# A change to a kernel

A Trainium2 kernel in Tile. Each change is traced through the code before it is run; then its result is given, and at the end why.

## The inputs

From the reference program:

~~~python
kernel_name = 'mk_cond_seq_d1_seqx_r2_8b4419'
_drawn_inputs = setup_inputs
def setup_inputs(seed: int=0):
    np.random.seed(seed)
    _w = jnp.asarray
    def _rec_inputs():
        import jax
        import jax.numpy as jnp
        _rk = jax.random.key(seed)
        x = -0.0003929 + 0.9999 * jax.random.normal(jax.random.fold_in(_rk, 1), (4, 1024, 512), jnp.float32)
        _lenS = 1024 - jax.random.randint(jax.random.fold_in(_rk, 7), (4,), 0, max(1, 1024 // 4) + 1, jnp.int32)
        _lenS2 = 1024 - jax.random.randint(jax.random.fold_in(_rk, 8), (4,), 0, max(1, 1024 // 4) + 1, jnp.int32)
        cond_256 = -0.0209273 + 1.04763 * jax.random.normal(jax.random.fold_in(_rk, 11), (4, 128), jnp.float32)
        return (x, cond_256)
    x, cond_256 = _rec_inputs()
    def _L0_cond_setup():
        import jax, jax.numpy as jnp
        import numpy as np
        EPS = 1e-06
        def act_quant(x):
            scale = 127.0 / jnp.clip(jnp.max(jnp.abs(x), axis=-1, keepdims=True), 1e-05, None)
            return jnp.clip(jnp.round(x * scale), -128.0, 127.0) / scale
        def weight_quant(w):
            scale = 1.0 / jnp.clip(jnp.mean(jnp.abs(w)), 1e-05, None)
            return jnp.clip(jnp.round(w * scale), -1.0, 1.0) / scale
        key = jax.random.key(seed)
        k0, k1, k2, k3, k4 = jax.random.split(key, 5)
        B, S, D, FF, C = (4, 2048, 512, 2048, 128)
        return {'x': jax.random.normal(k0, (B, S, D), jnp.float32), 'cond': jax.random.normal(k1, (B, C), jnp.float32), 'norm_w': jax.random.normal(k2, (D, C), jnp.float32) * 0.02, 'up_w': jax.random.normal(k3, (2 * FF, D), jnp.float32) * 0.02, 'down_w': jax.random.normal(k4, (D, FF), jnp.float32) * 0.02}
    _L0_cond_all = _L0_cond_setup()
    _L0_cond_in = {k: v for k, v in _L0_cond_all.items() if k in ('norm_w', 'up_w', 'down_w')}
    del _L0_cond_all
    return {'x': x, 'cond_256': cond_256, 'L0_cond_norm_w': _L0_cond_in['norm_w'], 'L0_cond_up_w': _L0_cond_in['up_w'], 'L0_cond_down_w': _L0_cond_in['down_w']}
def setup_inputs(seed=0):
    import zlib
    import numpy as np
    out = dict(_drawn_inputs(seed))
    spreads = {}
    factors = {}
    for name, (base, spread) in spreads.items():
        noise = np.random.default_rng([zlib.crc32(name.encode()), seed]).standard_normal(out[name].shape)
        drawn = base * np.exp(spread * noise) if base else spread * noise
        out[name] = jnp.asarray(drawn.astype(out[name].dtype))
    for name, factor in factors.items():
        out[name] = (out[name] * factor).astype(out[name].dtype)
    return out
~~~

## The kernel

This version passes the check below. Parts that the changes do not touch are left out, as marked.

~~~python
from contextlib import ExitStack
import concourse.bass as bass
import concourse.tile as tile
from concourse import bass_isa, mybir
from concourse.masks import make_identity
from concourse._compat import with_exitstack
# ... lines 7 to 12 stand in the diff
AX = mybir.AxisListType
PSUM = bass.MemoryType.PSUM
P = 128
EXPONENT = 0x7F800000
MAGIC = 1.5 * 2.0**23
EPS = 1e-6
W_UP = 2.0**12
X_UP = 2.0**8
# ... lines 21 to 26 stand in the diff
    tc: tile.TileContext,
    x: bass.AP,
    cond: bass.AP,
    norm_w: bass.AP,
    up_w: bass.AP,
    down_w: bass.AP,
    out: bass.AP,
):
    nc = tc.nc
    PE, ACT, DVE, POOL, SP = nc.tensor, nc.scalar, nc.vector, nc.gpsimd, nc.sync
    B, S, D = x.shape
    C = cond.shape[1]
    FF = down_w.shape[1]
    TOK = 512
    HALF = D // 2
    NA = TOK // P
    NK = D // P
    NJ = FF // P
    xf = x.flatten_outer_dims()
    of = out.flatten_outer_dims()
    xv = xf.rearrange("(b h a r) d -> b a r h d", b=B, h=2, a=NA)
    cpool = ctx.enter_context(tc.tile_pool(name="const", bufs=1))
    sm = ctx.enter_context(tc.tile_pool(name="small", bufs=2))
    wpool = ctx.enter_context(tc.tile_pool(name="work", bufs=2))
    psum = ctx.enter_context(tc.tile_pool(name="psum", bufs=2, space=PSUM))
    ident = cpool.tile([P, P], F32, name="ident")
    neghalf = cpool.tile([P, 4], F32, name="neghalf")
    DVE.memset(neghalf, -0.5)
    one = cpool.tile([P, 1], F32, name="one")
    DVE.memset(one, 1.0)
    ones = one.to_broadcast([P, P])
    R = cpool.tile([P, 2, NA * 2048], F32, name="R")
# ... lines 59 to 65 stand in the diff
    DVE.memset(col[:, 0:1], 0.0)
    for n in (1, 2, 4, 8, 16):
        DVE.tensor_scalar(col[:, n : 2 * n], col[:, :n], float(n), None, ALU.add)
    DVE.transpose(row, col)
    DVE.memset(ident, 0.0)
    for n in range(0, P, 32):
        c = slice(n, n + 32)
        DVE.tensor_tensor(ident[c, c], row[c], col[c], ALU.is_equal)
    warm = H[:, 9, 0].bitcast(F16)[:, :TOK]
    DVE.memset(warm, 0.0)
    am_dram = tc.dram_tile([B, 2 * TOK], F32, name="am_dram")
    rows_dram = tc.dram_tile([B, D], F32, name="rows_dram")
    def t_view(b):
        v = R[:, b % 2].bitcast(F16)[:, : NA * C_ALL * 2 * HALF]
# ... lines 80 to 86 stand in the diff
    XP = XP.rearrange("p (l k t) -> p l k t", l=2, k=NK)
    S_more = R[:, 0, 4096 : 4096 + 7 * HALF].bitcast(F16).rearrange(
        "p (c w f) -> p c w f", c=7, w=2
    )
    A21 = R[:, 0, 6144 : 6144 + 768].bitcast(F16).rearrange("p (n w f) -> p n w f", n=3, w=2)
    def s_tile(g):
        if g >= NJ:
            return SXY[:, (g + 1) % 2]
        return S_more if g % 3 == 2 else SXY[:, g % 3]
    def h_slots(g, n=1):
        s = g % NSLOT
        return H[:, s : s + n]
# ... lines 99 to 101 left out
    def bank(tag, bufs, shape=None, name=None):
        return psum.tile(shape or [P, TOK], F32, name=name or tag, tag=tag, bufs=bufs)
    def po_bank(name, shape=None):
        return bank("po", 3, shape, name)
    scT = cpool.tile([P, NK, B], F32, name="scT")
    dx = cpool.tile([P, B], F32, name="dx")
    ux = cpool.tile([P, B], F32, name="ux")
    nw = R[:, 1, 0:512].rearrange("p (k c) -> p k c", k=NK)
    cb = R[:, 1, 512:1024].rearrange("p (b c) -> p b c", b=B)
    dots = R[:, 1, 1024 : 1024 + C]
    junk = R[:, 1, 2048:4096].rearrange("p (n d) -> p n d", d=D)
# ... lines 113 to 116 left out
    def cond_first_row():
        pc = bank("B", 1, name="pc")
        PE.matmul(pc[:, :C], ones[:1, :], cn, start=True, stop=True)
        return pc
    def cond_scale(b, rows):
        for k in range(NK):
            DVE.scalar_tensor_tensor(
                dots, nw[:, k], 1.0, rows[:, :C], ALU.mult, ALU.mult, accum_out=scT[:, k, b : b + 1]
            )
    def cond_scale_rest():
        n = B - 1
        v = H[:, 9:11].rearrange("p s h t -> p (s h t)")[:, : n * NK * C]
        v = v.rearrange("p (b k c) -> p b k c", b=n, k=NK)
        s = cb[:, 1:].rearrange("p b (o c) -> p b o c", o=1).to_broadcast([P, n, NK, C])
        w = nw.rearrange("p (o k) c -> p o k c", o=1).to_broadcast([P, n, NK, C])
        DVE.tensor_tensor(v, w, s, ALU.mult)
# ... lines 133 to 169 left out
        SP.dma_start(out=sc, in_=rows_dram[b].partition_broadcast(P))
# ... lines 171 to 210 left out
    def w_turn(j, banks=None, ts=(1, 0)):
# ... lines 212 to 222 left out
    def w_high(j, ts=(1, 0)):
        gate, a21, a22 = a_parts(j)
        g, v = (p.rearrange("p (n f) -> p n f", n=2) for p in pw[j])
        if 1 in ts:
            ACT.copy(gate[:, :, 0], g)
        if 0 in ts:
            ACT.copy(a21[:, 0], v[:, 0])
            ACT.copy(a22[:, 0], v[:, 1])
    def w_low(j, ts=(1, 0)):
        gate, a21, a22 = a_parts(j)
        g, v = (p.rearrange("p (n f) -> p n f", n=2) for p in pw[j])
        if 1 in ts:
            DVE.tensor_tensor(gate[:, :, 1], g, gate[:, :, 0], ALU.subtract)
        if 0 in ts:
            DVE.tensor_tensor(a21[:, 1], v[:, 0], a21[:, 0], ALU.subtract)
            DVE.tensor_tensor(a22[:, 1], v[:, 1], a22[:, 0], ALU.subtract)
    def w_evac(j):
        for n in range(2):
            ACT.copy(wf(j)[:, 2 * n : 2 * n + 2].rearrange("p n f -> p (n f)"), pw[j][n])
    def s_sums(j):
        a11, a12, a21, a22 = (wf(j)[:, n] for n in range(4))
        POOL.tensor_tensor(sf[:, 0], a21, a22, ALU.add)
        POOL.tensor_tensor(sf[:, 2], a11, a21, ALU.subtract)
        POOL.tensor_tensor(sf[:, 1], sf[:, 0], a11, ALU.subtract)
        POOL.tensor_tensor(sf[:, 3], a12, sf[:, 1], ALU.subtract)
    def s_parts(j):
        s = s_tile(j)
        return (s[:, 2:5], sf[:, 0:3]), (s[:, 6:7], sf[:, 3:4])
    def s_high(j):
        for s, f in s_parts(j):
            ACT.copy(s[:, :, 0], f)
    def s_low(j, eng):
        for s, f in s_parts(j):
            eng.tensor_tensor(s[:, :, 1], f, s[:, :, 0], ALU.subtract)
    def s_spill(j):
        SP.dma_start(out=s_dram[j], in_=s_tile(j).rearrange("p c w f -> p (c w f)"))
    CUT = 5 * 2 * HALF
    def s_load_x(g):
        s = s_tile(g)[:, 0:5].rearrange("p c w f -> p (c w f)")
        SP.dma_start(out=s, in_=s_dram[g % NJ, :, :CUT])
    def s_load_y(g):
        s = s_tile(g)[:, 5:7].rearrange("p c w f -> p (c w f)")
        SP.dma_start(out=s, in_=s_dram[g % NJ, :, CUT:])
    wmean = cpool.tile([P, 1], F32, name="wmean")
    wsc = cpool.tile([P, 1], F32, name="wsc")
    wsum = cpool.tile([P, 2 * NK], F32, name="wsum")
    HF = FF // 2
# ... lines 270 to 277 stand in the diff
        ACT.activation(jk, d_part(n), AF.Abs, accum_out=wsum[:, n : n + 1])
    def d_total():
        part = sm.tile([P, 1], F32, name="wpart", bufs=1)
        DVE.tensor_reduce(part, wsum, AX.X, ALU.add)
        return part
    def d_mean(part):
        pm = po_bank("pmean", [P, 1])
        PE.matmul(pm, ones, part, start=True, stop=True)
        DVE.tensor_scalar(wmean, pm, 1.0 / (D * FF), 1e-5, ALU.mult, ALU.max)
        DVE.reciprocal(wsc, wmean)
    def d_round(n):
# ... lines 289 to 299 stand in the diff
    class Tokens:
        def __init__(self, b, a, at=None, nx_at=None):
            self.b, self.a = b, a
            if at is None:
                self.xn = wpool.tile([P, 2, D], F32, name=f"xn_{b}_{a}", tag="xn", bufs=1)
                self.xt = wpool.tile([P, 4, HALF], F32, name=f"xt_{b}_{a}", tag="xt", bufs=1)
            else:
                v = h_slots(at, 2)
                self.xn = v[:, 0]
                self.xt = v[:, 1].rearrange("p h (n d) -> p (h n) d", n=2)
            self.nx_at = nx_at
        def load(self):
            SP.dma_start(out=self.xn, in_=xv[self.b, self.a])
        def norm(self):
            b, a = self.b, self.a
            jk = self.xt.rearrange("p (h n) d -> p h (n d)", h=2)
            ssq = sm.tile([P, 2], F32, name=f"ssq_{b}_{a}", tag="ssq")
            self.rs = sm.tile([P, 2], F32, name=f"rs_{b}_{a}", tag="rs")
            for h in range(2):
                ACT.activation(
                    jk[:, h], self.xn[:, h], AF.Square, accum_out=ssq[:, h : h + 1]
                )
            rsqrt(ssq, self.rs)
        def scale(self, sc):
            xn, xt = self.xn, self.xt
            for h in range(2):
                if self.b == 1:
                    r = self.rs[:, h : h + 1]
                    DVE.scalar_tensor_tensor(xn[:, h], xn[:, h], r, sc, ALU.mult, ALU.mult)
                    continue
                ACT.activation(xn[:, h], xn[:, h], AF.Copy, scale=self.rs[:, h : h + 1])
                POOL.tensor_tensor(xn[:, h], xn[:, h], sc, ALU.mult)
            if self.b > 1:
                self.sums()
        def sums(self):
            xn, xt = self.xn, self.xt
            b11, b21 = xn[:, 0, :HALF], xn[:, 0, HALF:]
            b12, b22 = xn[:, 1, :HALF], xn[:, 1, HALF:]
            POOL.tensor_tensor(xt[:, 3], b22, b12, ALU.subtract)
            POOL.tensor_tensor(xt[:, 1], b12, b11, ALU.subtract)
            POOL.tensor_tensor(xt[:, 2], xt[:, 3], b11, ALU.add)
            POOL.tensor_tensor(xt[:, 0], b21, xt[:, 2], ALU.subtract)
        def parts(self):
            nx = self.nx
            return [
                (nx[:, 0:2], self.xn[:, 0].rearrange("p (c d) -> p c d", c=2)),
# ... lines 346 to 348 left out
        def high(self):
            if self.nx_at is None:
                self.nx = wpool.tile(
# ... lines 352 to 369 left out
    def product(c, g, ps, start, stop):
        s = s_tile(g)[:, SX[c] if c in SX else 5 + SY[c]]
        s = s.rearrange("p w (k f) -> p w k f", k=2)
        tv = t_view(g // NJ)
        o = ps.rearrange("p (a t) -> p a t", t=P)
        for n, (w, l, k) in enumerate(TERMS):
            PE.matmul(
                o, s[:, w, k, :], tv[:, :, c, l, k, :],
                start=start and n == 0, stop=stop and n == len(TERMS) - 1,
                skip_group_check=True,
            )
    def plain(j, t, h, ps):
        gate, a21, a22 = a_parts(j)
        a = [gate[:, 0], gate[:, 1]] if t else [a21, a22]
# ... lines 384 to 387 left out
        for n, (w, l, k) in enumerate(terms):
            PE.matmul(
# ... lines 390 to 393 left out
    def gains(b):
        sg[b] = sm.tile([P, NJ, 2], F32, name=f"sg_{b}", tag="sg")
        DVE.tensor_scalar(sg[b], sw, dx[:, b : b + 1], None, ALU.mult)
    def gain(g, t):
        return sg[g // NJ][:, g % NJ, t : t + 1]
    def h_half(g, h):
        return h_slots(g)[:, 0, h]
    def nothing():
        pass
    def plain_half(j, h, between=nothing):
        pg = bank(*(("A", 2) if h or j == 1 else ("B", 1)), name=f"pg_{j}_{h}")
        plain(j, 1, h, pg)
        t1 = wpool.tile([P, TOK], F32, name=f"g_{j}_{h}", tag="t1")
        ACT.activation(t1, pg, AF.Gelu, scale=gain(j, 1))
        between()
        pv = bank("E", 2, name=f"pv_{j}_{h}")
        plain(j, 0, h, pv)
        DVE.scalar_tensor_tensor(h_half(j, h), pv, gain(j, 0), t1, ALU.mult, ALU.mult)
    def plain_first(between):
        ps = {1: bank("B", 1, name="pg_0_0"), 0: bank("A", 2, name="pv_0_0")}
        gate, a21, a22 = a_parts(0)
# ... lines 415 to 418 left out
        for n, (t, w, l, k) in enumerate(order):
            if n in between:
                between[n]()
            a = [gate[:, 0], gate[:, 1]] if t else [a21, a22]
            a = a[k // 2].rearrange("p w (k f) -> p w k f", k=2)
            PE.matmul(
                ps[t], a[:, w, k % 2, :], XP[:, l, k, :TOK],
                start=w + l + k == 0, stop=l == 1 and k == NK - 1,
            )
        t1 = wpool.tile([P, TOK], F32, name="g_0_0", tag="t1")
# ... lines 429 to 441 stand in the diff
            product(0, g, cur["A"], True, True)
            pb = bank("B", 1, name=f"B_{g}")
            ACT.copy(pb, cur["A"])
            cur["E"] = bank("E", 2, name=f"E_{g}")
            product(4, g, cur["E"], True, True)
            cur["v"] = wpool.tile([P, TOK], F32, name=f"v_{g}", tag="v")
            ACT.copy(cur["v"], cur["E"])
            if not prev:
                first_value()
            product(1, g, pb, False, True)
            cur["t1"] = wpool.tile([P, TOK], F32, name=f"t1_{g}", tag="t1")
            ACT.activation(cur["t1"], pb, AF.Gelu, scale=gain(g, 1))
        if prev:
            product(3, g - 1, prev["A"], False, True)
            DVE.scalar_tensor_tensor(
                h_half(g - 1, 0), prev["A"], gain(g - 1, 0), prev["t1"], ALU.mult, ALU.mult
            )
        x()
        if up and prev:
            first_value()
        middle()
        y()
        if prev:
            product(2, g - 1, prev["E"], False, True)
            DVE.tensor_tensor(prev["t2"], prev["E"], prev["t2"], ALU.add)
            ACT.activation(prev["t2"], prev["t2"], AF.Gelu, scale=gain(g - 1, 1))
        if up:
            product(6, g, cur["A"], False, True)
            DVE.tensor_tensor(cur["v"], cur["A"], cur["v"], ALU.add)
        if prev:
            DVE.scalar_tensor_tensor(
                h_half(g - 1, 1), prev["v"], gain(g - 1, 0), prev["t2"], ALU.mult, ALU.mult
            )
        late()
        z()
    def pair_max(b, i, h):
        v = h_slots(b * NJ + 2 * i, 2)[:, :, h].rearrange("p j t -> p t j")
# ... lines 479 to 481 left out
        gm = []
        def largest():
            gm.append(wpool.tile([P, TOK], F32, name=f"gm_{b}_{i}_{h}", tag="gm", bufs=1))
            DVE.tensor_reduce(gm[0], v, AX.X, ALU.max, apply_absolute_value=True)
        return [largest, lambda: DVE.tensor_tensor(m, m, gm[0], ALU.max)]
    ready = sm.tile([P, 1], F32, name="ready", bufs=1)
    DVE.memset(ready, 0.0)
    def get_ready():
        POOL.partition_all_reduce(ready, ready, P, bass_isa.ReduceOp.max)
    def am_tile(b):
        return wpool.tile([P, 2 * TOK], F32, name=f"am_{b}", tag="am", bufs=1)
    def token_max(b, h, am):
        c = slice(h * TOK, (h + 1) * TOK)
        POOL.partition_all_reduce(am[:, c], m_view(b, h), P, bass_isa.ReduceOp.max)
    def token_scale(h, am):
        c = slice(h * TOK, (h + 1) * TOK)
        yield 0.5, lambda: DVE.tensor_scalar(
            am[:, c], am[:, c], 1e-5, 1.0 / 127.0, ALU.max, ALU.mult
        )
        def part(n):
            c = slice(n * P, (n + 1) * P)
            return lambda: DVE.reciprocal(am[:, c], am[:, c])
        for n in range(h * NA, (h + 1) * NA):
            yield 0.9, part(n)
    def token_turn(b, am, h0=0, h1=2):
        c = slice(h0 * TOK, h1 * TOK)
        SP.dma_start(out=am_dram[b : b + 1, c], in_=am[0:1, c])
    def token_undo(b, dq, h0=0, h1=2):
        n = slice(h0 * NA, h1 * NA)
        v = am_dram[b : b + 1, h0 * TOK : h1 * TOK].rearrange("o (n p) -> p (o n)", p=P)
        SP.dma_start(out=dq[:, n], in_=v)
        def bring():
            DVE.reciprocal(dq[:, n], dq[:, n])
# ... lines 515 to 534 stand in the diff
    def down_load(b, h, a):
# ... lines 536 to 552 stand in the diff
    DVE.memset(eps, EPS)
    ACT.dma_start(out=cn, in_=cond[0:1])
    SP.dma_start(out=nw, in_=norm_w.rearrange("(k p) c -> p k c", p=P))
    ACT.activation(start_t, one, AF.Sqrt)
    X0 = H[:, 4:8].rearrange("p s h d -> p (s h) d")
    def first_load(n, m=1):
        SP.dma_start(
            out=X0[:, n : n + m],
            in_=xf[n * P : (n + m) * P, :].rearrange("(s p) d -> p s d", p=P),
        )
    ssq0 = sm.tile([P, 8], F32, name="ssq0", bufs=1)
    rs0 = sm.tile([P, 8], F32, name="rs0", bufs=1)
    def first_sum(n, eng=ACT):
        v, j, a = X0[:, n], junk[:, n % 4], ssq0[:, n : n + 1]
        if eng is ACT:
            ACT.activation(j, v, AF.Square, accum_out=a)
        else:
            eng.scalar_tensor_tensor(j, v, 1.0, v, ALU.mult, ALU.mult, accum_out=a)
    def rsqrt_start(t, y):
        z = sm.tile([P, NA], F32, name="newton", bufs=1)
        ACT.activation(z, t, AF.Sqrt, scale=1.0 / D, bias=eps)
        DVE.tensor_scalar(t, t, 1.0 / D, EPS, ALU.mult, ALU.add)
        DVE.reciprocal(y, z)
        DVE.tensor_tensor(z, y, y, ALU.mult)
        DVE.scalar_tensor_tensor(z, z, -0.5, t, ALU.mult, ALU.mult)
        DVE.scalar_tensor_tensor(y, z, 1.5, y, ALU.add, ALU.mult)
    def first_scale(n, eng):
        r = rs0[:, n : n + 1]
        if eng is ACT:
            ACT.activation(X0[:, n], X0[:, n], AF.Copy, scale=r)
        else:
            eng.tensor_scalar(X0[:, n], X0[:, n], r, 1.0, ALU.mult, ALU.mult)
    def first_turn(n, pts):
        for k in range(NK):
            c = (n % NA) * P
            PE.transpose(pts[k][:, c : c + P], X0[:, n, k * P : (k + 1) * P], ident)
    def first_high(h, k, pt):
        c = slice(h * TOK, (h + 1) * TOK)
        ACT.activation(XP[:, 0, k, c], pt, AF.Copy, scale=scT[:, k, 0:1])
    def first_low(h, k, pt, eng=DVE):
        c = slice(h * TOK, (h + 1) * TOK)
        eng.scalar_tensor_tensor(
            XP[:, 1, k, c], pt, scT[:, k, 0:1], XP[:, 0, k, c], ALU.mult, ALU.subtract
        )
    def keep_warm(n):
        pz = bank("A", 2, name="pz")
# ... lines 599 to 655 left out
    PAIRS = {
# ... lines 657 to 660 left out
    def first_batch(j, sc):
# ... lines 662 to 680 left out
        if j == 5:
            part = d_total()
        plain_half(j, 0)
        if j == 3:
            pd = cond_spread(dg, 1, B, "po")
            cond_undo(pd, 1, B)
            cond_rows()
        pairs = PAIRS.get(j, ())
        for i, h in pairs[:2]:
            for f in pair_max(0, i, h):
                f()
        if j + 1 < NJ:
            s_high(j + 1)
            s_low(j + 1, POOL)
            s_spill(j + 1)
        if j + 2 < NJ:
# ... lines 697 to 699 left out
            w_low(j + 2)
        plain_half(j, 1)
        if j == 5:
            d_mean(part)
        for i, h in pairs[2:]:
# ... lines 705 to 710 left out
        for n in D_SUM.get(j, ()):
# ... lines 712 to 722 left out
    def second_slot():
        w_turn(1)
        w_high(1)
        w_low(1, (1,))
        w_range(2)
        w_gain(2)
        w_scale(2)
        w_low(1, (0,))
# ... lines 731 to 738 stand in the diff
        first_scale(7, DVE)
    def other_half():
        ptx = [po_bank(f"ptx_1_{k}") for k in range(3)] + [bank("A", 2, name="ptx_1_3")]
        for n in range(NA, 2 * NA):
# ... lines 743 to 746 left out
    def s_all(j):
        s_high(j)
        s_low(j, POOL)
# ... lines 750 to 772 left out
    mx = cond_largest(1, B)
# ... lines 774 to 782 left out
    w_low(3)
    pm = cond_over(mx, 1, B, "po")
# ... lines 785 to 790 left out
    dg = cond_range(pm, 1, B)
# ... lines 792 to 799 left out
    w_low(4)
# ... lines 801 to 808 left out
            cond_bring(1, sc)
        first_batch(j, sc if j >= 5 else None)
    PIECES = [
        (0, 0), (0, 1), (1, 0), (1, 1), (2, 0), (3, 0), (4, 0), (5, 0), (6, 0), (2, 1), (7, 0),
# ... lines 813 to 821 stand in the diff
            self.items = []
        def add(self, slot, cost, f, due=None):
            self.items.append((slot, cost, f, due))
        def run(self, now, budget):
            n = 0
            while n < len(self.items):
                slot, cost, f, due = self.items[n]
                assert due is None or now <= due, (now, due)
                if slot > now or (cost > budget and due != now):
                    n += 1
                    if slot <= now:
                        break
                    continue
                del self.items[n]
                budget -= cost
                f(now)
            return budget
    AFTER = {"x": "y", "y": "z"}
    def after(now, n=1):
        j, p = now
        for _ in range(n):
            j, p = (j, AFTER[p]) if p in AFTER else (j + 1, "x")
        return j, p
    def add_pair(dve, act, b, i, h, at, then=None):
        steps = pair_max(b, i, h)
        for n, f in enumerate(steps):
# ... lines 848 to 851 left out
            dve.add(at, 1.25 if n == 0 else 0.72, go)
    def add_pieces(dve, act, b, s, pieces, at):
        for i, h in pieces:
            slot = min(2 * i + 2, 6 if h == 0 else 8)
            def go(now, i=i, h=h, slot=slot):
                quant_scale(b, i, h, s)
                if (i, h) in BY_VECTOR:
                    quant_round(b, i, h)
                else:
                    act.add(after(now), 1.05, lambda now: quant_up(b, i, h), (slot, "y"))
# ... lines 862 to 867 stand in the diff
        gains(b)
        am = am_tile(b - 1)
        dq = state[b - 1] = sm.tile([P, 2 * NA], F32, name=f"dq_{b}", tag="dq")
        last_pair = NJ // 2 - 1
# ... lines 872 to 876 left out
        for h in range(2):
            for cost, f in token_scale(h, am):
                dve.add((1, "x"), cost, lambda now, f=f: f())
        add_pieces(dve, act, b - 1, am, PIECES, (2, "x"))
        for i in range(NJ // 2 - 1):
# ... lines 882 to 887 stand in the diff
            steps[1, "z"] = [(bring, (0.4, 0))]
            p0 = b * NJ + 12
            plan = [
                (None, p0, ((6, "z"), (7, "x"), (7, "y"), (9, "y"), (10, "x"), (10, "z"))),
                (p0 + 4, None, ((9, "y"), (10, "x"), (10, "y"), (11, "y"), (12, "x"), (12, "x"))),
                (None, None, ((10, "y"), (11, "x"), (11, "y"), (13, "x"), (13, "y"), (13, "z"))),
                (p0 + 2, p0 + 4, ((9, "z"), (12, "x"), (12, "y"), (14, "x"), (14, "y"), (14, "z"))),
            ]
            for a, (at, nx_at, places) in enumerate(plan):
                def make(a=a, at=at, nx_at=nx_at, b=b):
                    toks[a] = Tokens(b + 1, a, at, nx_at)
# ... lines 899 to 905 left out
                    lambda a=a: toks[a].turn(),
                ]
                costs = ((0, 0), (0, 1.6), (0, 1.5), (0, 2.1), (2.6, 0), (0, 0))
                for place, f, c in zip(places, fs, costs):
# ... lines 910 to 942 stand in the diff
                bring_dq = token_undo(b - 1, dq)
            if j == 6:
                bring_dq()
            if j == NJ - 1:
# ... lines 947 to 953 stand in the diff
                s_load_y(g + 1)
        assert not act.items and not dve.items, (b, dve.items, act.items)
    b = B - 1
# ... lines 957 to 989 stand in the diff
            yield f
        for i in range(NJ // 2):
            yield lambda i=i: quant_scale(b, i, h, am)
            if i % 3 == 2:
# ... lines 994 to 998 left out
                yield rounds
    XR = R[:, (b - 1) % 2, 0 : 2 * NA * D].rearrange("p (n d) -> p n d", d=D)
    def last_loads():
        for n in range(2 * NA):
# ... lines 1003 to 1036 stand in the diff
        for f in work:
            f()
# ... lines 1039 to 1050 stand in the diff
def kernel(**inputs):
    import numpy as _np
    import concourse.bacc as _bacc
    import concourse.tile as _tile
# ... lines 1055 to 1058 left out
    for name in _INS:
        a = _np.ascontiguousarray(inputs[name])
        arrays[f"in_{name}_dram"] = a
        args.append(nc.dram_tensor(f"in_{name}_dram", a.shape, _mybir.dt.from_np(a.dtype), kind="ExternalInput").ap())
    for i, (shape, dtype) in enumerate(_OUTS):
        dt = _mybir.dt.from_np(_np.dtype(dtype))
        args.append(nc.dram_tensor(f"out_{i}_dram", shape, dt, kind="ExternalOutput").ap())
# ... lines 1066 to 1070 left out
~~~

## The check

Each version is built for the chip and then run in the instruction-level simulator with its race detector on. The run must end, and the outputs must be finite and agree with the reference within bounds. A version can fail by a data race, a semaphore race, a deadlock, NaN or inf, wrong values, a read of memory that it has not written, or a refusal by the build. The simulator fills memory that was never written with NaN and refuses most reads of bytes that still belong to an earlier tile. Tile gives a tile its slot at its first write; tiles of one tag take their slots in the order in which the code first writes them, while other ready work may be reordered; a deadlock over slots is found when the kernel is built.

## Change 1, to the kernel above

~~~diff
--- before.py
+++ after.py
@@ -7,6 +7,7 @@
 F32 = mybir.dt.float32
 F16 = mybir.dt.float16
 BF16 = mybir.dt.bfloat16
+F8 = mybir.dt.float8e4
 I32 = mybir.dt.int32
 AF = mybir.ActivationFunctionType
 ALU = mybir.AluOpType
@@ -21,6 +22,10 @@
 C_ALL = 7
 SX = {0: 0, 1: 1, 4: 2, 5: 3, 6: 4}
 SY = {3: 0, 2: 1}
+W_AT = {
+    "B11": (0, 0), "B12": (0, 1), "B21": (1, 0), "B22": (1, 1),
+    "T1": (2, 0), "T3": (2, 1), "T2": (3, 0), "T4": (3, 1),
+}
 @with_exitstack
 def glu_quant_kernel(
     ctx: ExitStack,
@@ -59,7 +64,8 @@
     M_AT = NA * C_ALL * HALF
     NSLOT = NJ + 2
     H = cpool.tile([P, NSLOT, 2, TOK], F32, name="H")
-    wd = cpool.tile([P, NJ, D], BF16, name="wd")
+    wd = cpool.tile([P, 2, 4, NJ // 2, P], BF16, name="wd")
+    wd8 = wd.bitcast(F8).rearrange("p c k j (o y) -> p c k j o y", y=2)
     SXY = cpool.tile([P, 2, 7, 2, HALF], F16, name="SXY")
     s_dram = tc.dram_tile([NJ, P, 7 * 2 * HALF], F16, name="s_dram")
     col, row = H[:, 8, 0, :32], H[:, 8, 0, 32:64]
@@ -80,7 +86,7 @@
         return v.rearrange("p (a c l k t) -> p a c l k t", a=NA, c=C_ALL, l=2, k=2)
     def q_view(b):
         v = R[:, b % 2].bitcast(BF16)
-        return v.rearrange("p (h j t) -> p h j t", h=2, j=NJ)
+        return v.rearrange("p (a h j t) -> p a h j t", a=NA, h=2, j=NJ)
     def m_view(b, h):
         return R[:, b % 2, M_AT + TOK * h : M_AT + TOK * (h + 1)]
     XP = R[:, 0, 0:4096].bitcast(F16)
@@ -270,8 +276,10 @@
     ND = 2 * NK
     def d_part(n):
         return R[:, 1, n * HF : (n + 1) * HF]
+    def d_at(n):
+        return n // 4 + 2 * (n % 2), n // 2 % 2, n % 2
     def d_load(n):
-        c, u = n // 2, n % 2
+        c, u, _ = d_at(n)
         SP.dma_start(out=d_part(n), in_=down_w[c * P : (c + 1) * P, u * HF : (u + 1) * HF])
     def d_sum(n):
         jk = wpool.tile([P, HF], BF16, name=f"djk_{n}", tag="gm", bufs=1)
@@ -289,11 +297,23 @@
         dn = d_part(n)
         DVE.tensor_scalar(dn, dn, wsc, 1.0, ALU.mult, ALU.min)
         DVE.tensor_scalar(dn, dn, -1.0, MAGIC, ALU.max, ALU.add)
+    tn = []
     def d_put(n):
-        c, u = n // 2, n % 2
-        tn = wpool.tile([P, HF], BF16, name=f"tn_{n}", tag="gm", bufs=1)
-        ACT.activation(tn, d_part(n), AF.Copy, bias=-MAGIC)
-        SP.dma_start_transpose(wd[:, u * NJ // 2 : (u + 1) * NJ // 2, c * P : (c + 1) * P], tn)
+        _, u, y = d_at(n)
+        if y == 0:
+            tn.append(wpool.tile([P, HF], BF16, name=f"tn_{n}", tag="v"))
+        t8 = tn[-1].bitcast(F8).rearrange("p (f y) -> p f y", y=2)
+        ACT.activation(t8[:, :, y], d_part(n), AF.Copy, bias=-MAGIC, saturate=False)
+        if y:
+            SP.dma_start_transpose(wd[:, n // 4, u], tn[-1])
+    def w_block(name):
+        k, y = W_AT[name]
+        return wd8[:, :, k, :, :, y]
+    D_SUMS = [("T1", "B12", "B11"), ("T2", "B22", "T1"), ("T3", "B22", "B12"), ("T4", "B21", "T2")]
+    def d_sums(n):
+        o, m, l = (w_block(name) for name in D_SUMS[n])
+        for c in range(2):
+            POOL.tensor_tensor(o[:, c], m[:, c], l[:, c], ALU.subtract, saturate=False)
     def rsqrt(ssq, rs):
         DVE.tensor_scalar(ssq, ssq, 1.0 / D, EPS, ALU.mult, ALU.add)
         POOL.tensor_tensor(rs, ssq, neghalf[:, : rs.shape[-1]], ALU.pow)
@@ -429,13 +449,16 @@
         ACT.activation(t1, ps[1], AF.Gelu, scale=gain(0, 1))
         DVE.scalar_tensor_tensor(h_half(0, 0), ps[0], gain(0, 0), t1, ALU.mult, ALU.mult)
     live = {}
-    def slot(g, x=nothing, y=nothing, z=nothing, middle=nothing, late=nothing):
+    def slot(
+        g, x=nothing, y=nothing, z=nothing, early=nothing, middle=nothing, late=nothing
+    ):
         up = g < B * NJ
         prev = live.pop(g - 1, None)
         def first_value():
             product(5, g, cur["A"], False, True)
             cur["t2"] = wpool.tile([P, TOK], F32, name=f"t2_{g}", tag="t2")
             ACT.copy(cur["t2"], cur["A"])
+        early()
         if up:
             cur = live[g] = {}
             cur["A"] = bank("A", 2, name=f"A_{g}")
@@ -515,20 +538,22 @@
             DVE.tensor_scalar(dq[:, n], dq[:, n], wmean, None, ALU.mult)
         return bring
     def grid_of(b, i, h):
-        return h_slots(b * NJ + 2 * i, 2)[:, :, h], q_view(b)[:, h, 2 * i : 2 * i + 2]
+        return h_slots(b * NJ + 2 * i, 2)[:, :, h], q_view(b)[:, :, h, 2 * i : 2 * i + 2]
+    def by_tile(v):
+        return v.rearrange("p j (a t) -> p a j t", a=NA)
     def quant_scale(b, i, h, s):
         v, _ = grid_of(b, i, h)
         r = s[:, h * TOK : (h + 1) * TOK].rearrange("p (o t) -> p o t", o=1)
         DVE.tensor_tensor(v, v, r.to_broadcast([P, 2, TOK]), ALU.mult)
     def quant_round(b, i, h):
         v, q = grid_of(b, i, h)
-        DVE.tensor_scalar(q, v, MAGIC, MAGIC, ALU.add, ALU.subtract)
+        DVE.tensor_scalar(q, by_tile(v), MAGIC, MAGIC, ALU.add, ALU.subtract)
     def quant_up(b, i, h):
         v, _ = grid_of(b, i, h)
         ACT.activation(v, v, AF.Copy, bias=MAGIC)
     def quant_down(b, i, h):
         v, q = grid_of(b, i, h)
-        ACT.activation(q, v, AF.Copy, bias=-MAGIC)
+        ACT.activation(q, by_tile(v), AF.Copy, bias=-MAGIC)
     def rows_of(b, h, a):
         r = b * S + h * TOK + a * P
         return slice(r, r + P)
@@ -536,17 +561,77 @@
         xr = wpool.tile([P, D], F32, name=f"xr_{b}_{h}_{a}", tag="xr")
         SP.dma_start(out=xr, in_=xf[rows_of(b, h, a), :])
         return xr
-    def down_mm(b, h, a, po, js, c=slice(None)):
+    def down_mm(b, h, a, po, js, y0=0, y1=2):
         q = q_view(b)
+        n = NJ // 2
         for j in js:
             PE.matmul(
-                po, q[:, h, j, a * P : (a + 1) * P], wd[:, j, c],
+                po.rearrange("p (y c o) -> p y c o", c=2, o=P),
+                q[:, a, h, j],
+                wd8[:, :, j // n, j % n, :, y0:y1].rearrange("p c o y -> p y c o"),
                 start=j == 0, stop=j == NJ - 1,
             )
     def down_end(b, h, a, po, xr, dq, c=slice(None), eng=SP):
         n = h * NA + a
         DVE.scalar_tensor_tensor(xr, po, dq[:, n : n + 1], xr, ALU.mult, ALU.add)
         eng.dma_start(out=of[rows_of(b, h, a), c], in_=xr)
+    class Pair:
+        def __init__(self, b, a):
+            self.b, self.a = b, a
+            self.s = {}
+        def part(self, h, u, dt=BF16):
+            v = R[:, self.b % 2].bitcast(dt)
+            v = v.rearrange("p (a h u n) -> p a h u n", a=NA, h=2, u=2)
+            return v[:, self.a, h, u]
+        def sum1(self, place):
+            self.s[1] = place.bitcast(BF16)
+            POOL.tensor_tensor(self.s[1], self.part(1, 0), self.part(1, 1), ALU.add)
+        def sums(self, place2=None, place4=None):
+            a11, a12, a21 = self.part(0, 0), self.part(0, 1), self.part(1, 0)
+            self.s[2] = place2.bitcast(F16) if place2 is not None else self.part(0, 0, F16)
+            self.s[4] = place4.bitcast(F16) if place4 is not None else self.part(0, 1, F16)
+            POOL.tensor_tensor(a21, a11, a21, ALU.subtract)
+            POOL.tensor_tensor(self.s[2], self.s[1], a11, ALU.subtract)
+            POOL.tensor_tensor(self.s[4], a12, self.s[2], ALU.subtract)
+            self.s[3] = a21
+        def product(self, w, name, bank, half, start, stop):
+            w = w.rearrange("p (j t) -> p j t", t=P)
+            t = w_block(name)
+            n = NJ // 2
+            for j in range(n):
+                m, po = t[:, :, j], bank[:, half * HALF : (half + 1) * HALF]
+                po = po.rearrange("p (c o) -> p c o", c=2)
+                if start and j in (0, n - 1):
+                    m = m.rearrange("p (y c) o -> p y c o", y=1).to_broadcast([P, 2, 2, P])
+                    po = bank.rearrange("p (y c o) -> p y c o", y=2, c=2)
+                PE.matmul(
+                    po, w[:, j], m, start=start and j == 0, stop=stop and j == n - 1,
+                    skip_group_check=True,
+                )
+        def first(self, banks):
+            self.banks = k1, _, k3 = banks
+            self.product(self.part(0, 0), "B11", k1, 1, True, True)
+            ACT.copy(k1[:, :HALF], k1[:, HALF:])
+            self.product(self.s[1], "T1", k3, 0, True, True)
+            self.product(self.part(0, 1), "B21", k1, 0, False, True)
+        def second(self):
+            k1, k2, _ = self.banks
+            self.product(self.s[2], "T2", k1, 1, False, True)
+            ACT.copy(k2[:, HALF:], k1[:, HALF:])
+            self.product(self.s[4], "B22", k1, 1, False, True)
+            self.product(self.s[3], "T3", k2, 1, False, True)
+            ACT.copy(k2[:, :HALF], k2[:, HALF:])
+            self.product(self.part(1, 1), "T4", k2, 0, False, True)
+        def end(self, xrs, dq):
+            b, a = self.b, self.a
+            c4 = self.banks[2][:, :HALF]
+            for h in range(2):
+                n, xr = h * NA + a, xrs[h]
+                d = dq[:, n : n + 1]
+                DVE.scalar_tensor_tensor(xr, self.banks[h], d, xr, ALU.mult, ALU.add)
+                v = xr[:, HALF:]
+                DVE.scalar_tensor_tensor(v, c4, d, v, ALU.mult, ALU.add)
+                SP.dma_start(out=of[rows_of(b, h, a), :], in_=xr)
     ctx.enter_context(tc.manual_schedule())
     start_t = sm.tile([P, 1], F32, name="start_t", bufs=1)
     eps = sm.tile([P, 1], F32, name="eps", bufs=1)
@@ -731,8 +816,8 @@
     def third_slot():
         w_turn(2)
         w_high(2)
+        w_low(2)
         w_evac(2)
-        w_low(2)
         first_scale(4, ACT)
         first_scale(5, DVE)
         first_scale(6, ACT)
@@ -813,9 +898,9 @@
         (3, 1), (4, 1), (5, 1), (6, 1), (7, 1),
     ]
     BY_VECTOR = {(0, 0), (0, 1), (1, 0), (4, 0), (6, 0), (7, 0), (7, 1)}
-    DOWN = {7: 1, 8: 1, 9: 1, 10: 1, 11: 2, 12: 2}
+    DOWN = {10: 0, 11: 1, 12: 2, 13: 3}
     SLOT_US = 9.07
-    TILE_US = 3.45
+    PAIR_US = 6.05 - 1.0
     OWN_US = 3.0
     class Filler:
         def __init__(self):
@@ -862,6 +947,17 @@
                     act.add(after(now), 1.05, lambda now: quant_down(b, i, h), (slot, "y"))
             cost = 1.29 + (0.8 if (i, h) in BY_VECTOR else 0)
             dve.add(at, cost, go, (slot, "z" if (i, h) in BY_VECTOR else "x"))
+    def old_places(a):
+        if a == 0:
+            v = wpool.tile([P, 2, D], F32, name="sq_0", tag="xn", bufs=1)
+            u = wpool.tile([P, 4, HALF], F32, name="sr_0", tag="xt", bufs=1)
+            return v[:, 0], v[:, 1], u.rearrange("p n d -> p (n d)")[:, :D]
+        if a == 1:
+            v = wpool.tile([P, C_ALL, 2, HALF], F16, name="sq_1", tag="nx", bufs=1)
+            v = v.rearrange("p c l d -> p (c l d)").bitcast(F32)
+            return [v[:, n * D : (n + 1) * D] for n in range(3)]
+        v = h_slots(B * NJ, 2).rearrange("p s h t -> p (s h) t")
+        return [v[:, n] for n in range(3)]
     state = {}
     for b in range(1, B):
         dve, act = Filler(), Filler()
@@ -882,6 +978,7 @@
             for h in range(2):
                 add_pair(dve, act, b, i, h, (2 * i + 3, "x"))
         steps = {}
+        pairs = {}
         if b + 1 < B:
             sc = cond_load_scale(b + 1)
             bring = lambda b=b, sc=sc: cond_bring(b + 1, sc)
@@ -910,33 +1007,52 @@
                     steps.setdefault(place, []).append((f, c))
         for j in range(NJ):
             g = b * NJ + j
-            downs = [(n // NA, n % NA) for n in range(2 * NA)]
-            done = sum(v for k, v in DOWN.items() if k < j)
-            downs = downs[done : done + DOWN.get(j, 0)] if b + 1 < B else []
-            xrs = [down_load(b - 1, h, a) for h, a in downs]
-            pos = []
-            left = SLOT_US + TILE_US * len(downs) - OWN_US + 0.4
+            down = b + 1 < B and j in DOWN
+            if down:
+                pair, a = pairs[j], DOWN[j]
+                xrs = [down_load(b - 1, h, a) for h in range(2)]
+            left = SLOT_US + PAIR_US * down - OWN_US + 0.4
             mine = {p: [sum(c[e] for _, c in steps.get((j, p), ())) for e in range(2)] for p in "xyz"}
             left -= sum(mine[p][0] for p in "xyz")
-            act_left = {"x": 2.7, "y": 2.2 if downs else 1.1, "z": 0}
+            act_left = {"x": 2.7, "y": 2.2 if down else 1.1, "z": 0}
             def run(p):
                 nonlocal left
                 for f, _ in steps.get((j, p), ()):
                     f()
                 if p == "x":
-                    cap = min(left, 3.9 - mine["x"][0] - (0 if downs else mine["y"][0]))
+                    cap = min(left, 3.9 - mine["x"][0] - (0 if down else mine["y"][0]))
                     left -= cap - dve.run((j, p), cap)
                 elif p == "z":
                     left = dve.run((j, p), left)
                 if p != "z":
                     act.run((j, p), act_left[p] - mine[p][1])
+            def early():
+                if down:
+                    pair.first([po_bank(f"po_{b}_{a}_{n}") for n in range(3)])
+                    pair.sums()
             def middle():
-                for h, a in downs:
-                    pos.append(po_bank(f"po_{b}_{h}_{a}"))
-                    down_mm(b - 1, h, a, pos[-1], range(NJ))
+                if down:
+                    pair.second()
             def late():
-                for (h, a), xr, po in zip(downs, xrs, pos):
-                    down_end(b - 1, h, a, po, xr, dq)
+                if down:
+                    pair.end(xrs, dq)
+                if b == 1 and j + 1 == min(DOWN):
+                    for n in range(3):
+                        PE.matmul(
+                            po_bank(f"po_set_{n}").rearrange("p (a t) -> p a t", t=P),
+                            s_tile(g)[:, 0, 0, :P], t_view(b)[:, :, 0, 0, 0, :],
+                            start=True, stop=True,
+                        )
+                if b + 1 < B and j + 1 in DOWN:
+                    pairs[j + 1] = Pair(b - 1, DOWN[j + 1])
+                    pairs[j + 1].sum1(h_slots(g + 1)[:, 0, 0])
+            if b == 1 and 3 <= j < 3 + len(D_SUMS):
+                d_sums(j - 3)
+            if b + 1 == B and 9 <= j < 12:
+                pairs[j] = Pair(b - 1, j - 9)
+                places = old_places(j - 9)
+                pairs[j].sum1(places[0])
+                pairs[j].sums(*places[1:])
             if j == 4:
                 token_turn(b - 1, am)
             if j == 5:
@@ -947,7 +1063,7 @@
                 get_ready()
             elif b == 1 and j == 0:
                 get_ready()
-            slot(g, lambda: run("x"), lambda: run("y"), lambda: run("z"), middle, late)
+            slot(g, lambda: run("x"), lambda: run("y"), lambda: run("z"), early, middle, late)
             if g + 2 < B * NJ and (g + 2 >= NJ + 2):
                 s_load_x(g + 2)
             if g + 1 < B * NJ and (g + 1 >= NJ + 2):
@@ -957,33 +1073,37 @@
     am = am_tile(b)
     dq = sm.tile([P, 2 * NA], F32, name="dq_end", tag="dq")
     last = NJ // 2 - 1
-    old = [(n // NA, n % NA) for n in range(2 * NA)]
     XO = SXY.rearrange("p s c w f -> p (s c w f)").bitcast(F32)
-    OLD_AT = {2: 1792, 3: 2304, 4: 2816, 5: 0, 6: 512}
+    OLD_AT = {(0, 1): 1792, (1, 1): 2304, (0, 2): 2816, (1, 2): 0, (0, 3): 512}
     old_x = {}
-    def old_load(n):
-        if n in OLD_AT:
-            xr = XO[:, OLD_AT[n] : OLD_AT[n] + D]
-            SP.dma_start(out=xr, in_=xf[rows_of(b - 1, *old[n]), :])
+    def old_load(h, a):
+        if (h, a) in OLD_AT:
+            at = OLD_AT[h, a]
+            xr = XO[:, at : at + D]
+            SP.dma_start(out=xr, in_=xf[rows_of(b - 1, h, a), :])
         else:
-            xr = down_load(b - 1, *old[n])
-        old_x[n] = xr
-    def old_tile(n):
-        h, a = old[n]
-        name = f"po_{b}_{h}_{a}"
-        po = bank({3: "E", 5: "A", 7: "E"}[n], 2, name=name) if n in (3, 5, 7) else po_bank(name)
-        down_mm(b - 1, h, a, po, range(NJ))
-        return lambda: down_end(b - 1, h, a, po, old_x[n], state[b - 1])
-    for n in range(5):
-        old_load(n)
-    ends = [old_tile(0)]
+            xr = down_load(b - 1, h, a)
+        old_x[h, a] = xr
+    old = [pairs[9 + a] for a in range(3)]
+    def old_banks(a):
+        if a % 2 == 0:
+            return [po_bank(f"po_{b}_{a}_{n}") for n in range(3)]
+        return [bank(t, 1 if t == "B" else 2, name=f"po_{b}_{a}_{t}") for t in "BAE"]
+    def old_tile(a):
+        old[a].first(old_banks(a))
+        old[a].second()
+    def old_end(a):
+        old[a].end([old_x[h, a] for h in range(2)], state[b - 1])
+    for at in ((0, 0), (1, 0), (0, 1), (1, 1), (0, 2)):
+        old_load(*at)
+    old_tile(0)
     def half_max(h):
         for f in pair_max(b, last, h):
             f()
         token_max(b, h, am)
     def first_half():
         half_max(0)
-        ends.append(old_tile(1))
+        old_tile(1)
     slot(B * NJ, x=first_half, z=lambda: half_max(1))
     def half_steps(h):
         for _, f in token_scale(h, am):
@@ -1003,34 +1123,40 @@
             SP.dma_start(out=XR[:, n], in_=xf[rows_of(b, n // NA, n % NA), :])
     work = list(half_steps(0))
     work.insert(5, lambda: token_turn(b, am, 0, 1))
-    per = 3
-    for n in range(2, 2 * NA):
-        if n == 2:
-            for i in (5, 6):
-                old_load(i)
-        ends.pop(0)()
-        ends.append(old_tile(n))
-        if n == NA:
-            old_load(2 * NA - 1)
-            last_loads()
-        for f in work[:per]:
-            f()
-        del work[:per]
-    for f in ends + work:
+    for at in ((1, 2), (0, 3)):
+        old_load(*at)
+    old_end(0)
+    old_load(1, 3)
+    old_tile(2)
+    for f in work[:7]:
+        f()
+    old_end(1)
+    last_loads()
+    pos = [bank("BAE"[h], 1 if h == 0 else 2, name=f"po_{b}_3_{h}") for h in range(2)]
+    for h in range(2):
+        down_mm(b - 1, h, 3, pos[h], range(NJ))
+    for f in work[7:12]:
+        f()
+    old_end(2)
+    for f in work[12:16]:
+        f()
+    for h in range(2):
+        down_end(b - 1, h, 3, pos[h], old_x[h, 3], state[b - 1])
+    for f in work[16:]:
         f()
     work = list(half_steps(1))
     work.insert(5, lambda: token_turn(b, am, 1, 2))
     for h in range(2):
         bring_dq = token_undo(b, dq, h, h + 1)
         if h == 0:
-            pos = [bank(t, 1 if t == "B" else 2, name=f"po_end_0_{n}") for n, t in enumerate("ABEA")]
+            pos = [po_bank(f"po_end_0_{a}") for a in range(3)] + [bank("E", 2, name="po_end_0_3")]
         else:
-            pos = [po_bank(f"po_end_1_{a}") for a in range(3)] + [bank("E", 2, name="po_end_1_3")]
-        cols = [slice(0, D)] * (NA - 1) + [slice(0, HALF if h else D)]
+            pos = [bank(t, 1 if t == "B" else 2, name=f"po_end_1_{n}") for n, t in enumerate("ABEA")]
+        ys = [2] * (NA - 1) + [1 if h else 2]
         cut = NJ - 4
         for j in range(0, cut, 2):
             for a in range(NA):
-                down_mm(b, h, a, pos[a][:, cols[a]], (j, j + 1), cols[a])
+                down_mm(b, h, a, pos[a][:, : HALF * ys[a]], (j, j + 1), 0, ys[a])
             for f in work[:4]:
                 f()
             del work[:4]
@@ -1039,12 +1165,12 @@
         work = []
         bring_dq()
         for a in range(NA):
-            c, xr = cols[a], XR[:, h * NA + a]
-            down_mm(b, h, a, pos[a][:, c], range(cut, NJ), c)
+            c, xr = slice(0, HALF * ys[a]), XR[:, h * NA + a]
+            down_mm(b, h, a, pos[a][:, c], range(cut, NJ), 0, ys[a])
             down_end(b, h, a, pos[a][:, c], xr[:, c], dq, c)
     c = slice(HALF, D)
-    po = bank("B", 1, name="po_end")[:, c]
-    down_mm(b, h, a, po, range(NJ), c)
+    po = po_bank("po_end")[:, c]
+    down_mm(b, h, a, po, range(NJ), 1, 2)
     down_end(b, h, a, po, xr[:, c], dq, c, ACT)
 _INS = ["x", "cond_256", "L0_cond_norm_w", "L0_cond_up_w", "L0_cond_down_w"]
 _OUTS = [((4, 1024, 512), "float32")]
~~~

### Trace

1. Hunks in order.
 - F8 and `W_AT` are added.
 - `wd` becomes [P,2,4,8,128] BF16 with the byte view `wd8`.
 - `q_view` becomes (a h j t).
 - `d_at`, `d_load` and `d_put` pair column blocks c and c+2 as bytes. `tn` moves from tag "gm" to "v". `d_sums` writes T1..T4 on POOL.
 - `slot` gains `early`.
 - `grid_of`, `by_tile` and `down_mm` follow the new layouts.
 - Class `Pair` is a seven-product scheme over three PSUM banks.
 - `w_low(2)` moves before `w_evac(2)`.
 - `DOWN` becomes slots 10..13 and `PAIR_US` is new.
 - `old_places` takes tags xn, xt, nx and H slots.
 - The batch loop gets the po_set matmuls, `sum1` and `d_sums`.
 - The tail gets new `old_tile` banks and work slices.

2. `wd` size: 2·4·8·128·2 = 16384 bytes against 16·512·2 = 16384. There is no growth. `tn` is 1024 BF16 = 2048 bytes, equal to the "v" tiles of 512 F32.

3. Weight layout.
 - `d_at`: n=0 gives (c0,u0,y0), n=1 (c2,u0,y1), n=3 (c2,u1,y1), n=4 (c1,u0,y0), n=7 (c3,u1,y1).
 - The transpose of 2-byte pairs goes to `wd[:, n//4, u]`, shape [P,8,128], so byte y of column o holds feature (n//4 + 2y)·128+o.
 - `down_mm` reorders to "p y c o", so the output column is y·256+c·128+o, which is the natural order.
 - k=u is the ff half, so B11=(0,0), B12=(0,1), B21=(1,0), B22=(1,1) match `W_AT`.
 - The transpose destination and byte width meet the 2-byte rule.
 - The call order of `d_put` is left out; pairing through `tn[-1]` needs each even n directly before its odd one.

4. Are the T blocks exact and written first? T1 is within ±2, T2 and T3 within ±3 and ±2, T4 = B21−T2 within ±4, small integers for the e4 format. `d_sums(j - 3)` runs at j=3..6 of b=1, in the order T1,T2,T3,T4. Each reads blocks already made, and the first product with T1 is at j=10.

5. Is the algebra right?
 - S1=A21+A22, S3=A11−A21, S2=S1−A11, S4=A12−S2. k1 high = P1, copied low, plus A12·B21 gives C11.
 - k1 high + S2·T2 = U2. This is copied to k2 high, then k1 gets S4·B22, and `end` adds S1·T1 from `c4`: C12.
 - k2 high + S3·T3 = U3, copied low, plus A22·(B21−T2) gives C21. U3 + `c4` gives C22.
 - All four agree. |S1| ≤ 256 is exact in BF16, S3 also. S2 reaches about 384 and S4 about 512, so F16 holds both.

6. Are operands overwritten too early? `first` uses `part(0, 0)`, S1 and `part(0, 1)` before `sums` puts S2 and S4 over them. `a21` becomes S3 only after `sum1` has read it. In `old_places` S2 and S4 go elsewhere, so A11 and A12 survive for the tail. The order is program order on tracked tiles.

7. Written-bits. k2 gets no start=True matmul in `Pair`, so its bits must already be set.
 - A VectorE or ScalarE write does not touch the bits, as the Trainium skill's PSUM page states.
 - po_set at b=1, j=9 makes three start matmuls of [P,4,128], 512 columns each, one per po bank.
 - k1 and k3 start with `to_broadcast([P, 2, 2, P])`, again all 512 columns. The bogus half gets j=0 and j=7 only; in k1 it is overwritten by `ACT.copy`, in k3 it is never read.
 - First-write order is k1, k3, k2, so slots permute between pairs, but every po bank keeps full bits.
 - For a=1 of the tail k2 is an "A" bank, set full width by `product(0, ...)`. This suspicion is closed by the po_set loop and the broadcast.

8. PSUM neighbours. After P6 PE must not add S4·B22 before ACT has copied k1 to k2. The copy reads the same bank that the matmul writes, a tracked dependence. ACT's copies inside one bank involve one engine. Later tiles are not released by any PE work behind them.

9. R region overlap, F32 columns. q part a covers 2048a..2048a+2047; t_view part a covers 1792a..1792a+1791.
 - Turn of a=0 is at (10,z), after pair 0 in middle of slot 10. Turn a=1 at (12,x) touches 1792..3583, parts 0 and 1, done in slots 10 and 11. Turn a=2 at (13,z) needs parts 1 and 2; a=3 at (14,z) needs 2 and 3. All are finished.
 - m_view is 7168..8191 and equals q of a=3, h=1. Those pieces need `am` of h=1, made by `token_max`. q of h=0 ends at 7168. No live maximum is lost.

10. H places. `sum1(h_slots(g + 1)[:, 0, 0])` for j+1=10..13: slot b·16+12 was nx of token 0 until its turn at (10,z), and `sum1` there comes in late of slot 11. `h_half(g+1, 0)` is written in slot g+2, after the pair. Earlier contents are pairs 4 and 5 of batch b−1, quantised by slot 8. In the tail, H slots 64%18=10 and 11 held batch 2's pair 7, also quantised by slot 8; batch 3 uses 12..17 and 0..9.

11. Filler assertions. Slots 7 and 8 lose their former down budget: left = 9.07−3+0.4 = 6.47. At worst pieces (3,1)..(7,1) wait: slot 7 x takes three (3.87), z one, slot 8 x the last at 2.09. ACT items due (8,y) run when due equals now. Pair maxima, at most 7·3.94 = 27.6, fit slots 8..15. An undated ACT item in front at (8,y) would break the loop; lines 848 to 851, which might add one, are left out.

12. Tail. po: three for tile 0, again for tile 2 after `old_end(0)`, then three after `old_end(2)`. Tile 1 takes B, E and the A bank not held by slot 63. `pos` for a=3 takes B and A after `old_end(1)`.
 - XO: 1792, 2304, 2816 lie in the buffer of g=62; 0 and 512 load after slot 64. (1,3) takes an xr slot after `old_end(0)`.
 - `last_loads` writes 0..4095, parts 0 and 1, both consumed. Parts 2 and 3 start at 4096. No slot cycle appears.

13. `by_tile(v)` gives [P,4,2,128], equal to q. `down_mm(..., 0, 1)` gives 256 columns, and the last call with (1,2) takes the other 256. `end` reads one PSUM tensor per VectorE op. GPSIMD works only on SBUF in `Pair` and `d_sums`.

14. `w_low(2)` still follows `w_high(2)`, and both it and the evacuation only read `pw[2]`; where `wf` lies is left out.

15. Open: BF16 or F16 stationary against F8 moving, and the `saturate=False` argument; the Trainium skill does not say either is refused or allowed. The `bufs` of the original "nx" tile is left out.

16. No fault was reached. The riskiest access is the accumulate onto ACT-written k2; the po_set matmuls, with the full-width start broadcasts, close it. The forecast is a pass, the residual risk being a refusal over mixed dtypes.

Verdict before the run: it passes the check (chance of passing: 77 in 100).

### Result

The version passed the check.

## Why change 1 passed

A near version deadlocked:

~~~text
DeadlockException: Deadlock detected!
Tile sq_0_2_2864 (needed by I-2866, InstTensorTensor from kernel.py::593) is waiting for a slot of tag 'xn' of pool 'work' (bufs=1); all of that tag's slots are held by xn_2_2_2833.
If the tiles on a line above must be live at the same time, raise bufs= for their tag or give some of them another tag.
  line 1159, in kernel: with _tile.TileContext(nc) as tc:
~~~

From that version to this one (the hunks that bear on the fault; 6 others are left out):

~~~diff
--- before.py
+++ after.py
@@ -457,4 +459,5 @@
             cur["t2"] = wpool.tile([P, TOK], F32, name=f"t2_{g}", tag="t2")
             ACT.copy(cur["t2"], cur["A"])
+        early()
         if up:
             cur = live[g] = {}
@@ -576,47 +579,48 @@
         def __init__(self, b, a):
             self.b, self.a = b, a
-            q = q_view(b)[:, a].rearrange("p h (u j) t -> p h u j t", u=2)
-            self.q = {(h, u): q[:, h, u] for h in range(2) for u in range(2)}
-        def sums(self):
-            b, a = self.b, self.a
-            if a % 2:
-                v = wpool.tile([P, C_ALL, 2, HALF], F16, name=f"sq_{b}_{a}", tag="nx", bufs=1)
-                v = v.rearrange("p c l d -> p (c l d)")
-                s = [v[:, n * 1024 : (n + 1) * 1024] for n in range(3)]
-            else:
-                v = wpool.tile([P, 2, D], F32, name=f"sq_{b}_{a}", tag="xn", bufs=1).bitcast(F16)
-                s = [v[:, n] for n in range(2)]
-                v = wpool.tile([P, 4, HALF], F32, name=f"sr_{b}_{a}", tag="xt", bufs=1)
-                s.append(v.bitcast(F16).rearrange("p n d -> p (n d)")[:, :1024])
-            s1, s2, s4 = (t.rearrange("p (j t) -> p j t", t=P) for t in s)
-            a11, a12, a21, a22 = (self.q[k] for k in ((0, 0), (0, 1), (1, 0), (1, 1)))
-            POOL.tensor_tensor(s1, a21, a22, ALU.add)
-            POOL.tensor_tensor(s2, s1, a11, ALU.subtract)
+            self.s = {}
+        def part(self, h, u, dt=BF16):
+            v = R[:, self.b % 2].bitcast(dt)
+            v = v.rearrange("p (a h u n) -> p a h u n", a=NA, h=2, u=2)
+            return v[:, self.a, h, u]
+        def sum1(self, place):
+            self.s[1] = place.bitcast(BF16)
+            POOL.tensor_tensor(self.s[1], self.part(1, 0), self.part(1, 1), ALU.add)
+        def sums(self, place2=None, place4=None):
+            a11, a12, a21 = self.part(0, 0), self.part(0, 1), self.part(1, 0)
+            self.s[2] = place2.bitcast(F16) if place2 is not None else self.part(0, 0, F16)
+            self.s[4] = place4.bitcast(F16) if place4 is not None else self.part(0, 1, F16)
             POOL.tensor_tensor(a21, a11, a21, ALU.subtract)
-            POOL.tensor_tensor(s4, a12, s2, ALU.subtract)
-            self.ops = [(a11, "B11"), (a12, "B21"), (s4, "B22"), (a22, "T4"), (s1, "T1"), (s2, "T2"), (a21, "T3")]
-        def product(self, c, po, start):
-            w, name = self.ops[c]
+            POOL.tensor_tensor(self.s[2], self.s[1], a11, ALU.subtract)
+            POOL.tensor_tensor(self.s[4], a12, self.s[2], ALU.subtract)
+            self.s[3] = a21
+        def product(self, w, name, bank, half, start, stop):
+            w = w.rearrange("p (j t) -> p j t", t=P)
             t = w_block(name)
             n = NJ // 2
             for j in range(n):
+                m, po = t[:, :, j], bank[:, half * HALF : (half + 1) * HALF]
+                po = po.rearrange("p (c o) -> p c o", c=2)
+                if start and j in (0, n - 1):
+                    m = m.rearrange("p (y c) o -> p y c o", y=1).to_broadcast([P, 2, 2, P])
+                    po = bank.rearrange("p (y c o) -> p y c o", y=2, c=2)
                 PE.matmul(
-                    po.rearrange("p (c o) -> p c o", c=2), w[:, j], t[:, :, j],
-                    start=start and j == 0, stop=j == n - 1,
+                    po, w[:, j], m, start=start and j == 0, stop=stop and j == n - 1,
+                    skip_group_check=True,
                 )
-        def products(self, banks):
-            self.banks = banks
-            o1, o2 = ([k[:, n * HALF : (n + 1) * HALF] for n in range(2)] for k in banks[:2])
-            c4 = banks[2][:, :HALF]
-            self.product(0, o1[1], True)
-            self.product(4, c4, True)
-            ACT.copy(o1[0], o1[1])
-            self.product(5, o1[1], False)
-            self.product(1, o1[0], False)
-            ACT.copy(o2[1], o1[1])
-            self.product(6, o2[1], False)
-            ACT.copy(o2[0], o2[1])
-            self.product(2, o1[1], False)
-            self.product(3, o2[0], False)
+        def first(self, banks):
+            self.banks = k1, _, k3 = banks
+            self.product(self.part(0, 0), "B11", k1, 1, True, True)
+            ACT.copy(k1[:, :HALF], k1[:, HALF:])
+            self.product(self.s[1], "T1", k3, 0, True, True)
+            self.product(self.part(0, 1), "B21", k1, 0, False, True)
+        def second(self):
+            k1, k2, _ = self.banks
+            self.product(self.s[2], "T2", k1, 1, False, True)
+            ACT.copy(k2[:, HALF:], k1[:, HALF:])
+            self.product(self.s[4], "B22", k1, 1, False, True)
+            self.product(self.s[3], "T3", k2, 1, False, True)
+            ACT.copy(k2[:, :HALF], k2[:, HALF:])
+            self.product(self.part(1, 1), "T4", k2, 0, False, True)
         def end(self, xrs, dq):
             b, a = self.b, self.a
@@ -944,4 +948,15 @@
             cost = 1.29 + (0.8 if (i, h) in BY_VECTOR else 0)
             dve.add(at, cost, go, (slot, "z" if (i, h) in BY_VECTOR else "x"))
+    def old_places(a):
+        if a == 0:
+            v = wpool.tile([P, 2, D], F32, name="sq_0", tag="xn", bufs=1)
+            u = wpool.tile([P, 4, HALF], F32, name="sr_0", tag="xt", bufs=1)
+            return v[:, 0], v[:, 1], u.rearrange("p n d -> p (n d)")[:, :D]
+        if a == 1:
+            v = wpool.tile([P, C_ALL, 2, HALF], F16, name="sq_1", tag="nx", bufs=1)
+            v = v.rearrange("p c l d -> p (c l d)").bitcast(F32)
+            return [v[:, n * D : (n + 1) * D] for n in range(3)]
+        v = h_slots(B * NJ, 2).rearrange("p s h t -> p (s h) t")
+        return [v[:, n] for n in range(3)]
     state = {}
     for b in range(1, B):
@@ -1012,15 +1027,31 @@
                 if p != "z":
                     act.run((j, p), act_left[p] - mine[p][1])
+            def early():
+                if down:
+                    pair.first([po_bank(f"po_{b}_{a}_{n}") for n in range(3)])
+                    pair.sums()
             def middle():
                 if down:
-                    pair.products([po_bank(f"po_{b}_{a}_{n}") for n in range(3)])
+                    pair.second()
             def late():
                 if down:
                     pair.end(xrs, dq)
+                if b == 1 and j + 1 == min(DOWN):
+                    for n in range(3):
+                        PE.matmul(
+                            po_bank(f"po_set_{n}").rearrange("p (a t) -> p a t", t=P),
+                            s_tile(g)[:, 0, 0, :P], t_view(b)[:, :, 0, 0, 0, :],
+                            start=True, stop=True,
+                        )
+                if b + 1 < B and j + 1 in DOWN:
+                    pairs[j + 1] = Pair(b - 1, DOWN[j + 1])
+                    pairs[j + 1].sum1(h_slots(g + 1)[:, 0, 0])
             if b == 1 and 3 <= j < 3 + len(D_SUMS):
                 d_sums(j - 3)
-            if b + 1 < B and j + 1 in DOWN:
-                pairs[j + 1] = Pair(b - 1, DOWN[j + 1])
-                pairs[j + 1].sums()
+            if b + 1 == B and 9 <= j < 12:
+                pairs[j] = Pair(b - 1, j - 9)
+                places = old_places(j - 9)
+                pairs[j].sum1(places[0])
+                pairs[j].sums(*places[1:])
             if j == 4:
                 token_turn(b - 1, am)
~~~

The easiest break was a scratch place for the operand sums while tokens still own the pool tiles. In the near version `sums` took tag "xn" (`bufs=1`) for even `a`.

At b=1, `Pair(0, 2)` ran its sums at j=11 before `slot`. Token 2 of batch 2 had loaded `xn_2_2` at (10,"y"). Its norm at (11,"x") and scale at (11,"y") came later in the code, and both issue POOL work: the `ALU.pow` in `rsqrt` and the multiply by `sc`. The POOL add into `sq_0_2` (I-2866; counted from the hunk header, line 593 is the `s1` add) waited for `xn_2_2` to be released, while that release needed POOL instructions behind the add. The message names the two tiles of this cycle; the POOL order that closes it is read from the code. The pair at j=9 escaped, likely because token 0's POOL multiplies at (7,"y") were already issued.

The passing version takes no work tile for batches 0 and 1. `sum1(h_slots(g + 1)[:, 0, 0])` uses a free H half, and `sums()` overwrites A11 and A12 after `early` has issued `pair.first`. Only `if b + 1 == B` calls `old_places` with "xn", "xt" and "nx". No tokens are made in that batch, and token 2 of batch 3 finished with "xn" at b=2.

The rule, one slot per tag plus POOL program order, comes from the code and the message.

The trace in hindsight. The forecast was right. Steps 6, 7 and 10 decided it: operands are overwritten only after their products, k2 keeps its bits, and the H halves are free.

One check is missing. Step 1 lists `old_places` under tags xn, xt and nx, but no later step sets those tags against `Tokens`; step 12 looks for slot cycles only in the tail.

Steps 3, 11, 14 and 15 left points on unprinted lines: the `d_put` order, lines 848 to 851, where `wf` lies, and the nx `bufs`. The pass settles for this checker that the builder accepts the F8 moving operand beside BF16 or F16 and `saturate=False`, and that the filler assertion holds. It settles nothing about the chip.

To carry over. When a change borrows a `bufs=1` tag for scratch, find the tile holding that tag at the new first write and check whether its remaining work includes instructions later on the same in-order engine as that write.
